# A change to a kernel

A Trainium2 kernel in raw Bass. Each change is traced through the code before it is run; then its result is given, and at the end why.

## The inputs

The reference program's inputs, by name, type and shape:

~~~text
L0_attn_x: float32 [2, 2048, 256]
L0_attn_means: float32 [8, 256]
L0_attn_prompt_weight: float32 [16, 256]
L0_attn_x_proj_weight: float32 [64, 256]
L0_attn_dt_projs_weight: float32 [256, 32]
L0_attn_dt_projs_bias: float32 [256]
L0_attn_A_logs: float32 [256, 16]
L0_attn_Ds: float32 [256]
L0_ffn_w_gate: float32 [256, 8]
L0_ffn_w1: float32 [8, 256, 512]
L0_ffn_w3: float32 [8, 256, 512]
L0_ffn_w2: float32 [8, 512, 256]
~~~

## The kernel

This version passes the check below. Parts that the changes do not touch are left out, as marked.

~~~python
from contextlib import ExitStack
import concourse.bass as bass
from concourse import mybir
F32 = mybir.dt.float32
U32 = mybir.dt.uint32
I32 = mybir.dt.int32
ALU = mybir.AluOpType
ACT = mybir.ActivationFunctionType
AX = mybir.AxisListType.X
P = 128
BATCH, LEN, D = 2, 2048, 256
TOK = BATCH * LEN
NT = TOK // P
KC = D // P
NB = 8
NS, DTR = 16, 32
NX = DTR + 2 * NS
E, H = 8, 512
HC = H // P
ROWW = D + 1
FT = (2 * TOK) // P + E - 1
FTP = FT + 1
CH = 512
NCH = TOK // CH
CPB = LEN // CH
TPC = CH // P
DG = 32
G = D // DG
NH = 4
RING = 4
SPI = G
SCAN_STEPS = (3, 4, 6, 7)
# ... lines 33 to 42 stand in the diff
    with ExitStack() as ctx:
        def sb(name, shape, dt=F32):
            return ctx.enter_context(nc.sbuf_tensor(name, shape, dt))
        def sem(name):
            return ctx.enter_context(nc.semaphore(name))
        def dram(name, shape):
            return nc.dram_tensor(name, shape, F32, kind="Internal").ap()
        xs_d = dram("xs_d", [TOK, D + 1])
# ... lines 51 to 68 stand in the diff
        whole = spare[:, 256:320].bitcast(I32)
        posf2 = spare[:, 320:384]
        prf = spare[:, 384:448].rearrange("p (a t) -> p a t", a=2)
        idp1 = spare[:, 448:480]
# ... lines 73 to 75 left out
        row = w2x[:, :].rearrange("p (t c) -> p t c", c=ROWW)
# ... lines 77 to 80 left out
        ids = sb("ids", [P, NT], U32)
        state = sb("state", [P, G * NH])
        keep = sb("keep", [P, NCH + 1])
# ... lines 84 to 95 stand in the diff
        ye = pool[:, 2560:3072].rearrange("p (s c) -> p s c", s=2)
        flat = ring[:, :, :, :].rearrange("p a b c -> p (a b c)")
        def prep_buffers(v, el1, osort):
# ... lines 99 to 105 left out
        ut = [v.rearrange("p (k c) -> p k c", k=KC) for v in (pool[:, 1032:2056], flat[:, 1032:2056], flat[:, 6144:7168])]
# ... lines 107 to 115 left out
        xin = ring[:, :, :, :].rearrange("p a b c -> p (a b c)").rearrange("p (t c) -> p t c", c=D)
        tmp = bc[:, :, :, :, :].rearrange("p a b c d -> p (a b c d)")
        room = [[tmp, 0, 2 * 2 * NH * CH], [late, 0, 4096]]
        def cut(n, parts=P):
            r = room[0] if room[0][1] + n <= room[0][2] else room[1]
            a = r[1]
            r[1] += n
            assert r[1] <= r[2]
            return r[0][0:parts, a:a + n]
# ... lines 125 to 131 stand in the diff
        lgT = cut(P)
        nat = cut(D * 3 + 64)
# ... lines 134 to 159 left out
        ct = cut(NB)
# ... lines 161 to 163 left out
        jt = cut(FTP, 1)
        ge = cut(FTP * NB, 1).rearrange("p (j k) -> p j k", k=NB)
        etf = cut(FTP, 1)
# ... lines 167 to 174 left out
        mrec = nat[0:NB, 3 * D + 1:3 * D + 2]
        pnat = cut(D, NS)
        xpnat = cut(D, NX)
# ... lines 178 to 184 stand in the diff
        fa = [ps("fa0", 512), ps("fa1", 512)]
        fb = [ps("fb0", 512), ps("fb1", 512)]
        pd = fb[1]
        pt = ps("pt", 512)
        py = ps("py", 512)
        pz = py
        rows_ps = [(fa[0][:, :], fb[0][:, :]), (pb[:, 0:512], pb[:, 512:1024])]
        x_ps = [fa[1][:, 0:CH // 2], fa[1][:, CH // 2:CH]]
# ... lines 193 to 209 stand in the diff
            eng.sem_inc(S["passed"], 1)
        def unit_index(chunk, g):
            return chunk * G + g
        def expert_turn(c, s):
            scans = len([m for m in SCAN_STEPS if m <= s])
            if isinstance(c, int) and c == 0:
                return s
            return c * (SPI + TPC) + (s + scans - TPC)
# ... lines 218 to 222 left out
        def landed(turn):
            return (turn + 2) * 16
        @block.sync
        def _(sp):
# ... lines 227 to 229 left out
            with sp.Fori(1, NCH // 2) as i:
                for h in range(2):
                    sp.wait_ge(x_sem[h], 16 * i)
                    apart(sp)
                    sp.dma_start(xin[:, bass.ds(8 * i + 4 * h, TPC), :],
                                 x_v[bass.ds(2 * i + h, 1), :, :, :].rearrange("o p j d -> (o p) j d")).then_inc(x_sem[h], 16)
# ... lines 236 to 242 stand in the diff
            xn_v = xn_d[0:TOK, :].rearrange("(q j p) d -> q p j d", p=P, j=TPC)
            for q in range(NCH):
                sp.wait_ge(S[f"ln_rows{q % 2}"], TPC * (q // 2 + 1))
                sp.dma_start(xn_v[q], row[:, TPC * q:TPC * q + TPC, 0:D]).then_inc(S["xn_put"], 16)
            xs_v = xs_d.rearrange("(q j p) c -> q p j c", p=P, j=TPC)
            def load_sorted(c):
                sp.wait_ge(S[f"xs_put{c // CPB}"], 16 * NT // BATCH)
                if c >= 2:
# ... lines 251 to 262 stand in the diff
                    sp.dma_start(dd_d[D * c + P * h:D * c + P * h + P, :],
                                 prep[c % 2]["dd"][h].rearrange("p k c -> p (k c)")).then_inc(S[f"dd_put{c % 2}{h}"], 16)
            def store_bc(c):
                sp.wait_ge(S["pr_xd"], c + 1)
# ... lines 267 to 272 stand in the diff
                    apart(sp)
                    sp.wait_ge(S["du_put"], unit_index(c, g) - 1)
                apart(sp)
# ... lines 276 to 278 left out
            def load_bc(c, parity, quarters=range(P // DG)):
                for q in quarters:
                    for r in range(2):
                        n = r * NS + NH * q
                        src = bc_d[bass.ds(c, 1), n:n + NH, :].rearrange("o n c -> o (n c)").to_broadcast([DG, NH * CH])
                        sp.dma_start(bc[DG * q:DG * q + DG, parity, r, :, :] if isinstance(parity, int) else
                                     bc[DG * q:DG * q + DG, bass.ds(parity, 1), r, :, :], src).then_inc(S["bc_in"], 16)
# ... lines 286 to 315 stand in the diff
                    load_bc(0, 0, [c - 2])
                if c == 3:
                    for h in range(KC):
# ... lines 319 to 335 stand in the diff
                        load_dd(c, s)
                    if s == 3:
                        if not isinstance(c, int):
                            sp.wait_ge(S["hc_done"], G * c)
                            apart(sp)
                        sp.wait_ge(S["bc_in"], 128 * (c + 1))
# ... lines 342 to 364 stand in the diff
            po.memset(ident[:, :], 0.0).then_inc(S["pool_step"], 1)
            po.memset(fold[:, :], 0.0).then_inc(S["pool_step"], 1)
            po.memset(tri, 1.0).then_inc(S["pool_step"], 1)
            po.wait_ge(S["pool_step"], 3)
# ... lines 369 to 392 left out
            po.wait_ge(S["ln_rows1"], NT // 2)
            po.wait_ge(S["pad_ready"], 1)
            po.dma_start(out[TOK:TOK + P, :], pad).then_inc(S["added"], 16)
            po.wait_ge(S["pos_ready"], 1)
            po.wait_ge(S["ln_rows0"], NT // 2)
# ... lines 398 to 430 stand in the diff
                    apart(po)
                po.wait_ge(S["added"], landed(turn - 1))
                apart(po)
                po.indirect_dma_start(out[:, :], bass.IndirectOffsetOnAxis(ap=meta.bitcast(U32)[:, slot, 0:1], axis=0),
                                      ye[:, parity, :], None, compute_op=ALU.add).then_inc(S["added"], 16)
            def add_scan(turn, c, n):
                po.wait_ge(S["yb_done"], c + 1)
                if not isinstance(c, int):
                    apart(po)
                po.wait_ge(S["added"], landed(turn - 1))
                apart(po)
                po.indirect_dma_start(out[:, :], bass.IndirectOffsetOnAxis(ap=idb[:, n:n + 1], axis=0), yb[:, n, :], None,
                                      compute_op=ALU.add).then_inc(S["added"], 16)
# ... lines 444 to 450 stand in the diff
                    for half in range(2):
                        states = slice(NH // 2 * half, NH // 2 * (half + 1))
                        c_rows = bc[:, 0, 1, states, :].rearrange("p n c -> p (n c)") if isinstance(c, int) else \
# ... lines 454 to 461 stand in the diff
            with po.Fori(1, NCH) as c:
# ... lines 463 to 470 stand in the diff
            po.wait_ge(S["added"], landed(REST_TURN + len(REST_ADDS) - 1))
        @block.scalar
# ... lines 473 to 482 stand in the diff
                for dst, src in group:
                    ac.dma_start(dst, src).then_inc(S[name], 16)
            ac.wait_ge(S["const_in"], 16 * CONST_LOADS)
            ac.wait_ge(S["norm_sq"], 1)
# ... lines 487 to 516 left out
            ac.wait_ge(S["const2_in"], 16 * CONST2_LOADS)
            ac.activation(aneg[:, :], aneg[:, :], ACT.Exp).then_inc(S["aneg_exp"], 1)
            def take_u(c):
                ac.wait_ge(S["pr_tr"], c + 1)
# ... lines 521 to 526 stand in the diff
                xd = prep[c % 2]["xd"]
                ac.wait_ge(S["pr_x"], c + 1)
                if c >= 2:
                    ac.wait_ge(S[f"bc_put{c % 2}"], 32 * (c // 2))
                    for h in range(KC):
                        ac.wait_ge(S[f"pr_dp{h}"], c - 1)
                ac.copy(xd, x_ps[c % 2]).then_inc(S["pr_xd"], 1)
# ... lines 534 to 549 left out
            def exps(c, g):
# ... lines 551 to 558 left out
                for n in range(NH):
                    ins = ac.activation(ring[:, g % RING, n, :], dd[:, g % 2, 0, :], ACT.Exp,
                                        scale=aneg[:, NH * g + n:NH * g + n + 1])
# ... lines 562 to 574 left out
            def hand_over(c):
# ... lines 576 to 579 left out
                ac.copy(yb[:, :, :].rearrange("p t c -> p (t c)"), ya[:, :, :].rearrange("p t c -> p (t c)")).then_inc(S["yb_done"], 1)
            def take_sum(c, g):
                u = unit_index(c, g)
                ac.wait_ge(S["sum_done"], u + 1)
# ... lines 584 to 602 stand in the diff
                ac.copy(xt[:, parity, :], bank[:, 0:D]).then_inc(S["xt_done"], 1)
            def tanh(j, parity):
                ac.wait_ge(S["a_done"], j + 1)
                ac.activation(sg[:, parity, :], fa[parity][:, :], ACT.Tanh, scale=0.5).then_inc(S["tanh_done"], 1)
# ... lines 607 to 665 left out
        def _(ve):
            chained = [0]
            def link(ins, base=0):
                chained[0] += 1
                ins.then_inc(S["chain"], 1)
# ... lines 671 to 677 stand in the diff
            link(ve.memset(keep[:, :], 1.0))
            ve.memset(keep[:, CPB:CPB + 1], 0.0).then_inc(S["dve_const"], 1)
            ve.wait_ge(S["const_in"], 16 * CONST_LOADS)
            ve.tensor_tensor_reduce(mjunk, mnat, mnat, 1.0, 0.0, ALU.mult, ALU.add, msum).then_inc(S["norm_sq"], 1)
# ... lines 682 to 687 left out
            with ve.Fori(0, NCH // 2) as i:
                base = i * LN_LINKS
                q8 = 2 * TPC * i
                for h in range(2):
                    ve.wait_ge(x_sem[h], 16 * (i + 1))
                    for t in range(TPC * h, TPC * h + TPC):
                        ins = ve.bn_stats(stats[:, t, :], xin[:, bass.ds(q8 + t, 1), :].rearrange("p o d -> p (o d)"))
                link(ins, base)
                apart(ve)
                for t in range(2 * TPC):
                    ins = ve.bn_aggr(mv[:, t, :], stats[:, t, :])
# ... lines 699 to 710 left out
                for t in range(TPC):
                    ve.tensor_scalar(row[:, bass.ds(q8 + t, 1), 0:D].rearrange("p o d -> p (o d)"),
                                     xin[:, bass.ds(q8 + t, 1), :].rearrange("p o d -> p (o d)"),
                                     mv[:, t, 0:1], rs[:, t:t + 1], ALU.subtract, ALU.mult).then_inc(S["ln_rows0"], 1)
            assert chained[0] - before_ln == LN_LINKS
# ... lines 716 to 734 stand in the diff
            def over_t(v):
                return v.rearrange("p (o k) -> p o k", o=1).to_broadcast([P, NT, NB])
# ... lines 737 to 754 left out
            half = NT * NB
# ... lines 756 to 798 left out
            link(ve.tensor_copy(whole, posf2))
            link(ve.tensor_scalar(whole, whole, P.bit_length() - 1, None, ALU.arith_shift_right))
# ... lines 801 to 811 stand in the diff
                link(ve.tensor_reduce(one, lo2, AX, ALU.add))
                link(ve.tensor_tensor(per_chunk[:, :].rearrange("p (b c) -> p b c", b=BATCH),
                                      one.rearrange("p (b o) -> p b o", o=1).to_broadcast([NB, BATCH, CPB]),
                                      c512.rearrange("p (b c) -> p b c", b=BATCH), ALU.subtract))
            def cluster_rows(c):
                if c >= 2:
                    ve.wait_ge(S["pr_x"], c - 1)
                if c:
                    ve.wait_ge(S["pr_os"], c)
# ... lines 821 to 842 stand in the diff
                ve.wait_ge(S["inv_step"], NGRP)
                link(ve.tensor_scalar(tab[:, :, 1], inv[:, 0, :], 0.0, padid, ALU.is_equal, ALU.mult))
                link(ve.scalar_tensor_tensor(tab.bitcast(U32)[:, :, 0], inv[:, 0, :], -1.0, tab[:, :, 1], ALU.add, ALU.add))
                ve.tensor_copy(tab[:, :, 1], inv[:, 1, :]).then_inc(S["tab_ready"], 1)
# ... lines 847 to 849 left out
            def prepare(c):
# ... lines 851 to 853 left out
                for h in range(KC):
                    ve.wait_ge(S["pr_ab"], KC * c + h + 1)
                    if c >= 2:
                        ve.wait_ge(S[f"dd_put{c % 2}{h}"], 16 * (c // 2))
                    ve.tensor_scalar(buf["dd"][h][:, 0, :], delta_ps[h][:, :], dtb[:, h:h + 1], 0.0, ALU.add,
# ... lines 859 to 867 stand in the diff
                    ve.wait_ge(S["pr_ln"], n + 1)
                    ve.wait_ge(S["pr_re"], n + 1)
                    ve.tensor_tensor(delta, delta, buf["el"][h], ALU.add).then_inc(S["pr_de"], 1)
# ... lines 871 to 873 left out
            def unit(c, g, parity):
                u = unit_index(c, g)
                ve.wait_ge(S["du_put"], u + 1)
                for half2 in range(2):
# ... lines 878 to 887 left out
                    for m in range(2):
                        n = 2 * half2 + m
                        r = ring[:, g % RING, n, :]
                        ve.tensor_tensor_scan(r, r, pb[:, CH * m:CH * m + CH], state[:, NH * g + n:NH * g + n + 1],
                                              ALU.mult, ALU.add).then_inc(S["scan_done"], 1)
                ve.wait_ge(S["scan_done"], 4 * u + 4)
                go_on = keep[:, c + 1:c + 2] if isinstance(c, int) else keep[:, bass.ds(c + 1, 1)]
# ... lines 895 to 907 stand in the diff
                s = sg[:, parity, :]
                ve.scalar_tensor_tensor(s, s, 1.0, fa[parity][:, :], ALU.add, ALU.mult).then_inc(S["s1_done"], 1)
                ve.wait_ge(S["s1_done"], j + 1)
                ve.wait_ge(S["b_done"], j + 1)
                ve.scalar_tensor_tensor(s, s, 0.5, fb[0][:, :], ALU.mult, ALU.mult).then_inc(S["silu_done"], 1)
# ... lines 913 to 924 left out
        def _(pe):
# ... lines 926 to 928 left out
            for k in range(KC):
# ... lines 930 to 934 left out
                for at in (0, NX):
                    ins = pe.matmul(pt[at:at + DTR, 192 + P * k:192 + P * k + P], dtnat[:, k, :], ident[:, :], start=True,
# ... lines 937 to 939 left out
            for k in range(KC):
                ins = pe.matmul(py[0:NB, 0:NS], mT[:, k, :], pT[:, k, :], start=(k == 0), stop=(k == KC - 1))
            ins.then_inc(S["ln_mm"], 2)
            pe.wait_ge(S["cp_ready"], 1)
            def turn_tokens(q):
# ... lines 945 to 947 left out
                for t in range(TPC):
                    pe.wait_ge(S[f"ln_rows{h}"], TPC * (q // 2) + t + 1)
                    for k, dst in enumerate((fa[h], fb[h])):
                        ins = pe.transpose(dst[:, P * t:P * t + P], row[:, TPC * q + t, P * k:P * k + P], ident[:, :])
# ... lines 952 to 975 left out
            def turn_rows(c):
                pe.wait_ge(S[f"xs_in{c % 2}"], 16 * (c // 2 + 1))
                if c == 0:
                    pe.wait_ge(S["ln_ev"], 2 * NCH)
                elif c == 1:
                    pe.wait_ge(S["ffn_pos_ready"], 1)
                else:
                    pe.wait_ge(S["pr_ut"], KC * (c - 1))
                for t in range(TPC):
                    for k in range(KC):
                        ins = pe.transpose(rows_ps[c % 2][k][:, P * t:P * t + P], prep[c % 2]["xsr"][:, t, P * k:P * k + P],
                                           ident[:, :])
                ins.then_inc(S["pr_tr"], 1)
            def project(c):
# ... lines 990 to 995 left out
                for k in range(KC + 1):
                    lhs, rhs = (xprojT[:, k, :], ut[c % 3][:, k, :]) if k < KC else (cpT[:, :], buf["osort"])
                    for to, tokens in halves:
                        ins = pe.matmul(x_ps[c % 2][to, :], lhs, rhs[:, tokens], start=(k == 0), stop=(k == KC),
                                        tile_position=(0, to.start))
                ins.then_inc(S["pr_x"], 1)
            def project_delta(c):
                pe.wait_ge(S["pr_xd"], c + 1)
                for turn, done in ((0, "pr_dh"), (1, "pr_dp")):
                    for h in range(KC):
                        n = (h + turn) % 2
                        at = NX * n
# ... lines 1008 to 1011 left out
                        pe.matmul(delta_ps[h][:, CH // 2 * n:CH // 2 * n + CH // 2], dtwT[at:at + DTR, P * h:P * h + P],
                                  prep[c % 2]["xd"][at:at + DTR, :], start=True, stop=True,
                                  tile_position=(at, 0)).then_inc(S[f"{done}{h}"], 1)
            def fold_states(c, g):
                u = unit_index(c, g)
# ... lines 1017 to 1026 stand in the diff
                pe.wait_ge(S["y1_done"], u + 1)
                if not (isinstance(c, int) and c == 0 and g == 0):
                    pe.wait_ge(S["ya_done"], u)
# ... lines 1030 to 1055 stand in the diff
                return pe.value_load(etab[0:1, bass.ds(j, 1)], min_val=0, max_val=E - 1)
            def up(j, parity, e):
                pe.wait_ge(S["xt_done"], j + 1)
                for w, dst, done in ((w1, fa[parity], S["a_done"]), (w3, fb[0], S["b_done"])):
                    if w is w3 and not (isinstance(j, int) and j == 0):
                        pe.wait_ge(S["silu_done"], j)
                    for k in range(KC):
                        ins = pe.matmul(dst[:, :], xt[:, parity, P * k:P * k + P],
                                        w[:, bass.ds(e * (KC * H) + H * k, H)], start=(k == 0), stop=(k == KC - 1))
                    ins.then_inc(done, 1)
            def turn_h(j, parity):
                pe.wait_ge(S["silu_done"], j + 1)
                for k in range(HC):
                    ins = pe.transpose(pt[:, P * k:P * k + P], sg[:, parity, P * k:P * k + P], ident[:, :])
                ins.then_inc(S["htr_done"], 1)
            def down(j, e):
                pe.wait_ge(S["ht_done"], j + 1)
                for k in range(HC):
                    ins = pe.matmul(py[:, 0:D], ht[:, P * k:P * k + P],
                                    w2[:, bass.ds(e * (HC * D) + D * k, D)], start=(k == 0), stop=(k == HC - 1))
                ins.then_inc(S["w2_done"], 1)
            pe.wait_ge(S["pr_de"], KC * NCH)
# ... lines 1078 to 1086 stand in the diff
                elif not (isinstance(c, int) and c == 0):
                    turn_y(c - 1, k + G - 3)
                if k >= 2:
# ... lines 1090 to 1093 left out
            def units_read(c, k):
                first = isinstance(c, int) and c == 0
# ... lines 1096 to 1099 left out
            def turn(c):
                e_down, e_up = expert_of(SPI * c), expert_of(SPI * c + 1)
                for s in range(SPI):
                    j = SPI * c + 1 + s
                    up(j, (s + 1) % 2, e_up)
                    e_next = expert_of(j + 1) if s + 1 < SPI else None
                    turn_h(j - 1, s % 2)
# ... lines 1107 to 1113 stand in the diff
                    down(j - 1, e_down)
                    e_down, e_up = e_up, e_next
            turn(0)
# ... lines 1117 to 1119 left out
            for j in REST:
# ... lines 1121 to 1126 left out
                if j + 1 < FT:
                    after_scan = j - REST[0] >= 3
                    if after_scan:
# ... lines 1130 to 1136 stand in the diff
                e_down, e_up = e_up, e_next
            pe.wait_ge(S["ht_done"], FT - 1)
            turn_h(FT - 1, (FT - 1) % 2)
            pe.wait_ge(S["ye_done"], FT)
# ... lines 1141 to 1155 left out
    for i, (shape, dtype) in enumerate(_OUTS):
# ... lines 1157 to 1162 left out
~~~

## The check

Each version is built for the chip and then run in the instruction-level simulator with its race detector on. The run must end, and the outputs must be finite and agree with the reference within bounds. A version can fail by a data race, a semaphore race, a deadlock, NaN or inf, wrong values, a read of memory that it has not written, or a refusal by the build. The simulator fills memory that was never written with NaN and refuses most reads of bytes that still belong to an earlier tile. The race detector takes semaphore waits and drains, with what follows from them, as order. Queue order serves between TensorE's matmuls and transposes, except in the row-tile case below; on another engine it does not order a compute instruction's write after an earlier compute instruction's read, whatever the distance. It also counts as data races, when nothing orders them, two engines on one PSUM bank and 32-partition quadrant, reads included; two matmuls from different row tiles of one tiling mode into one bank and quadrant; and two Pool instructions in which different Q7 cores both read or both write the same 16 partitions, the cores being counted from each operand's start partition. A wait on an engine's compute instruction covers its earlier compute instructions. Most reads of SBUF or PSUM bytes last written under another tensor's name are refused, padding included.

## Change 1, to the kernel above

~~~diff
--- before.py
+++ after.py
@@ -33,10 +33,10 @@
 REST_SCAN_STEPS = (1, 2, 3, 4)
 assert len(SCAN_STEPS) == TPC and SCAN_STEPS[-1] == SPI - 1
 REST = range(SPI * NCH + 1, FT)
-CONST_LOADS, CONST2_LOADS = 5, 7
+CONST_LOADS, CONST2_LOADS = 6, 6
 GRP = 8
 NGRP = 2 * NT // GRP
-HELD = E // 2
+HOT = 3
 EPS_LN, EPS_NORM = 1e-5, 1e-12
 BIG = 3.0e38
 def program(nc, x_in, means_in, prompt_in, xproj_in, dtw_in, dtb_in, alog_in, ds_in, gate_in, w1_in, w3_in, w2_in, out):
@@ -51,18 +51,17 @@
         xn_d = dram("xn_d", [TOK + P, D])
         bc_d = dram("bc_d", [NCH, 2 * NS, CH])
         dd_d = dram("dd_d", [NCH * D, 2 * CH])
+        u_d = dram("u_d", [NCH * D, CH])
         ring = sb("ring", [P, RING, NH, CH])
         bc = sb("bc", [P, 2, 2, NH, CH])
         late = sb("late", [P, 2 * 2 * CH + 2 * TPC * D])
         dd = late[:, 0:2048].rearrange("p (s r c) -> p s r c", s=2, r=2)
         w1 = sb("w1", [P, E * KC * H])
         w3 = sb("w3", [P, E * KC * H])
-        held = w1[:, HELD * KC * H:E * KC * H]
-        oh_b = [w3[:, g * GRP * 2 * FTP:(g + 1) * GRP * 2 * FTP].rearrange("p (t a j) -> p t a j", t=GRP, a=2)
-                for g in range(NGRP - 1)] + [held[:, 0:GRP * 2 * FTP].rearrange("p (t a j) -> p t a j", t=GRP, a=2)]
-        oh_a = [held[:, (h + 2) * GRP * P - P * GRP // 2:(h + 3) * GRP * P - P * GRP // 2].rearrange("p (t j) -> p t j", t=GRP)
-                for h in range(2)]
-        spare = held[:, 3584:4096]
+        oh_b = [w3[:, h * GRP * 2 * FTP:(h + 1) * GRP * 2 * FTP].rearrange("p (t a j) -> p t a j", t=GRP, a=2)
+                for h in range(HOT)]
+        oh_a = [w3[:, 3456 + h * GRP * P:3456 + (h + 1) * GRP * P].rearrange("p (t j) -> p t j", t=GRP) for h in range(HOT)]
+        spare = w3[:, 6528:7040]
         iota128 = spare[:, 0:P]
         low = spare[:, 128:192]
         high = spare[:, 192:256]
@@ -84,12 +83,14 @@
         aneg = sb("aneg", [P, G * NH])
         ident = sb("ident", [P, P])
         fold = sb("fold", [P, DG])
+        skip = sb("skip", [DG, D])
         y1 = sb("y1", [P, P])
         meta = sb("meta", [P, SPI, 2])
         tab = sb("tab", [P, FTP, 2])
         etab = sb("etab", [1, FTP], I32)
         pool = sb("pool", [P, 5128])
-        xr = pool[:, 0:512].rearrange("p (s c) -> p s c", s=2)
+        xr = [pool[:, at:at + D] for at in (0, 256, 3072, 3328)]
+        ug = pool[0:DG, 3584:4608].rearrange("p (s c) -> p s c", s=2)
         xt = pool[:, 512:1024].rearrange("p (s c) -> p s c", s=2)
         sg = pool[:, 1024:2048].rearrange("p (s c) -> p s c", s=2)
         ht = pool[:, 2048:2560]
@@ -125,7 +126,7 @@
         xnT = cut(2 * KC * CH).rearrange("p (s k c) -> p s k c", s=2, k=KC)
         lg = cut(NT * 16).rearrange("p (t c) -> p t c", c=16)
         pad = cut(D)
-        dsb = cut(D)
+        dcol = cut(G, DG)
         ones = cut(2 * NB * NT)
         tri = cut(P)
         wg = cut(KC * DG).rearrange("p (k c) -> p k c", k=KC)
@@ -178,7 +179,6 @@
         dtnat = cut(KC * DTR).rearrange("p (k r) -> p k r", k=KC)
         mT = cut(KC * NB).rearrange("p (k r) -> p k r", k=KC)
         pT = cut(KC * NS).rearrange("p (k r) -> p k r", k=KC)
-        skip = pool[:, 5128 - TPC * D:5128].rearrange("p (t c) -> p t c", c=D)
         def ps(name, cols):
             return ctx.enter_context(nc.psum_tensor(name, [P, cols], F32))
         pb = ps("pb", 1024)
@@ -193,17 +193,18 @@
         inv = py[:, 0:2 * FTP].rearrange("p (a j) -> p a j", a=2)
         delta_ps = [fb[1], pt]
         names = """passed x_in0 x_in1 const_in const2_in pad_ready xn_put w13_in w2_in ln_stats ln_var ln_sd ln_rows0 ln_rows1
-        ln_tr ln_ev ln_mm ln_lgt ln_back acc_ready acc_put pool_const dve_const small_tr small_cp cp_ready norm_sq
+        ln_tr ln_ev ln_mm ln_lgt ln_back skip_ready acc_put pool_const dve_const small_tr small_cp cp_ready norm_sq
         norm_sqrt norm_ready sqrt_v sqrt_done chain masks_ready ranks_ready gap_ready exp_gap probs_ready pos_ready
-        ffn_pos_ready pool_step xs_put0 xs_put1 oh_a_done oh_e_done oh_i_done oh_b_done inv_step tab_ready aneg_exp xs_in0 xs_in1 pr_tr pr_ut pr_os pr_x
+        ffn_pos_ready pool_step xs_put0 xs_put1 oh_a_done oh_e_done oh_b_done oh_p_done inv_step tab_ready aneg_exp xs_in0 xs_in1 pr_tr pr_ut pr_os pr_x
         pr_xd pr_dp0 pr_dp1 pr_dh0 pr_dh1 pr_ab pr_ex pr_ln pr_de pr_du bc_put0 bc_put1 dd_put00 dd_put01 dd_put10
-        dd_put11 pr_ids pr_re bc_in dd_in0 dd_in1 exp_done du_put dbu_done scan_done h_ready hc_done sum_done y1_done
-        ytr_done ya_done yb_done idb_done meta_in0 meta_in1 xr_in0 xr_in1 xtr_done xt_done a_done b_done tanh_done s1_done silu_done
+        dd_put11 u_put0 u_put1 u_put2 ug_in0 ug_in1 pr_ids pr_re bc_in dd_in0 dd_in1 exp_done du_put dbu_done scan_done h_ready hc_done sum_done y1_done
+        ytr_done ya_done yb_done idb_done meta_in0 meta_in1 xr_in0 xr_in1 xr_in2 xr_in3 xtr_done xt_done a_done b_done tanh_done s1_done silu_done
         htr_done ht_done w2_done ye_done added""".split()
         S = {n: sem(n) for n in names}
         x_sem = [S["x_in0"], S["x_in1"]]
         dd_in = [S["dd_in0"], S["dd_in1"]]
-        xr_in = [S["xr_in0"], S["xr_in1"]]
+        xr_in = [S[f"xr_in{k}"] for k in range(4)]
+        ug_in = [S["ug_in0"], S["ug_in1"]]
         meta_in = [S["meta_in0"], S["meta_in1"]]
         block = ctx.enter_context(nc.Block())
         def apart(eng):
@@ -236,7 +237,11 @@
             def load_up(e, w, src):
                 sp.dma_start(w[:, e * KC * H:(e + 1) * KC * H].rearrange("p (k h) -> p k h", k=KC),
                              src[e].rearrange("(k p) h -> p k h", p=P)).then_inc(S["w13_in"], 16)
-            for e in range(HELD):
+            acc_v = out[0:TOK, :].rearrange("(q j p) d -> q p j d", p=P, j=TPC)
+            for q in range(NCH):
+                sp.wait_ge(x_sem[q % 2], 16 * (q // 2 + 1))
+                sp.dma_start(acc_v[q], xin[:, TPC * q:TPC * q + TPC, :]).then_inc(S["acc_put"], 16)
+            for e in range(E):
                 load_up(e, w1, w1_in)
             sp.wait_ge(S["pad_ready"], 1)
             sp.dma_start(xn_d[TOK:TOK + P, :], pad).then_inc(S["xn_put"], 16)
@@ -251,12 +256,9 @@
                     sp.wait_ge(S["pr_tr"], c - 1)
                     sp.wait_ge(S["pr_ids"], c - 1)
                 sp.dma_start(prep[c % 2]["xsr"], xs_v[c]).then_inc(S[f"xs_in{c % 2}"], 16)
-            acc_v = out[0:TOK, :].rearrange("(q j p) d -> q p j d", p=P, j=TPC)
-            for q in range(NCH):
-                if q == NCH // 2:
-                    load_sorted(0)
-                sp.wait_ge(S["acc_ready"], q + 2)
-                sp.dma_start(acc_v[q], xin[:, TPC * q:TPC * q + TPC, :]).then_inc(S["acc_put"], 16)
+            def store_u(c):
+                sp.wait_ge(S["pr_ut"], KC * (c + 1))
+                sp.dma_start(u_d[D * c:D * c + D, :].rearrange("(k p) t -> p k t", p=P), ut[c % 3]).then_inc(S[f"u_put{c % 3}"], 16)
             def store_dd(c):
                 for h in range(KC):
                     sp.wait_ge(S["pr_du"], KC * c + h + 1)
@@ -267,6 +269,11 @@
                 for n in range(2):
                     sp.dma_start(bc_d[c][:, CH // 2 * n:CH // 2 * n + CH // 2],
                                  prep[c % 2]["xd"][NX * n + DTR:NX * n + NX, :]).then_inc(S[f"bc_put{c % 2}"], 16)
+            def load_u(c, g):
+                if not (isinstance(c, int) and c == 0 and g < 2):
+                    sp.wait_ge(S["sum_done"], unit_index(c, g) - 1)
+                    apart(sp)
+                sp.dma_start(ug[:, g % 2, :], u_d[bass.ds(unit_index(c, g) * DG, DG), :]).then_inc(ug_in[g % 2], 16)
             def load_dd(c, g):
                 if not (isinstance(c, int) and c == 0 and g < 2):
                     sp.wait_ge(S["exp_done"], unit_index(c, g) - 1)
@@ -286,30 +293,35 @@
             def load_down(e):
                 sp.dma_start(w2[:, e * HC * D:(e + 1) * HC * D].rearrange("p (k d) -> p k d", k=HC),
                              w2_in[e].rearrange("(k p) d -> p k d", p=P)).then_inc(S["w2_in"], 16)
+            load_sorted(0)
             sp.wait_ge(S["acc_put"], 16 * NCH)
+            sp.wait_ge(S["ln_rows0"], NT // 2)
+            sp.wait_ge(S["ln_rows1"], NT // 2)
             load_sorted(1)
             def load_meta(j, slot, parity):
                 sp.dma_start(meta[:, slot, :], tab[:, bass.ds(j, 1), :].rearrange("p o c -> p (o c)")).then_inc(meta_in[parity], 16)
             load_sorted(2)
+            store_u(0)
             store_bc(0)
             for c in range(NCH):
                 if c + 3 < NCH:
                     load_sorted(c + 3)
                 if c + 1 < NCH:
+                    store_u(c + 1)
                     store_bc(c + 1)
                 store_dd(c)
                 if c == 0:
                     for h in range(2):
                         sp.wait_ge(S[f"xs_put{h}"], 16 * NT // BATCH)
                     sp.wait_ge(S["xn_put"], 16 * (NCH + 1))
-                if c < NCH // 2:
-                    for e in (2 * c, 2 * c + 1):
-                        load_down(e)
-                else:
-                    if c == NCH // 2:
-                        sp.wait_ge(S["inv_step"], NGRP)
-                    for e in (2 * c - NCH, 2 * c - NCH + 1):
-                        load_up(e, w3, w3_in)
+                    sp.wait_ge(S["inv_step"], NGRP)
+                    sp.wait_ge(S["tab_ready"], 1)
+                    for j in range(4):
+                        if j >= 2:
+                            sp.wait_ge(meta_in[j % 2], 16)
+                        load_meta(j, j, j % 2)
+                load_down(c)
+                load_up(c, w3, w3_in)
                 if c == 2:
                     sp.wait_ge(S["bc_put0"], 32)
                 if 2 <= c < 2 + P // DG:
@@ -319,17 +331,14 @@
                         sp.wait_ge(S[f"dd_put0{h}"], 16)
                     load_dd(0, 0)
                     load_dd(0, 1)
-            sp.wait_ge(S["tab_ready"], 1)
-            for e in range(HELD, E):
-                load_up(e, w1, w1_in)
-            for j in range(4):
-                if j >= 2:
-                    sp.wait_ge(meta_in[j % 2], 16)
-                load_meta(j, j, j % 2)
             for n in range(KC * 2):
                 sp.wait_ge(S[f"dd_put{n // 2}{n % 2}"], 16 * NCH // 2)
             for n in range(2):
                 sp.wait_ge(S[f"bc_put{n}"], 32 * NCH // 2)
+            for n in range(3):
+                sp.wait_ge(S[f"u_put{n}"], 16 * ((NCH - 1 - n) // 3 + 1))
+            load_u(0, 0)
+            load_u(0, 1)
             def turn(c):
                 for s in range(SPI):
                     if not (isinstance(c, int) and s < 2):
@@ -342,23 +351,25 @@
                         if not isinstance(c, int):
                             apart(sp)
                     j = SPI * c + 1 + s
-                    sp.wait_ge(S["xtr_done"], j + 1)
+                    sp.wait_ge(S["xtr_done"], j + 2)
                     if not isinstance(c, int):
                         apart(sp)
-                    sp.wait_ge(meta_in[s % 2], 16 * (SPI // 2 * c + (s + 2) // 2 + 1))
+                    sp.wait_ge(meta_in[(s + 1) % 2], 16 * (SPI // 2 * c + (s + 3) // 2 + 1))
                     if not isinstance(c, int):
                         apart(sp)
-                    load_meta(j + 3, (s + 4) % SPI, s % 2)
+                    load_meta(j + 4, (s + 5) % SPI, (s + 1) % 2)
+                    if not (isinstance(c, int) and s < 2):
+                        load_u(c, s)
                     if 3 <= s < 3 + P // DG:
                         load_bc((c + 1) % NCH, (c + 1) % 2, [s - 3])
             turn(0)
             with sp.Fori(1, NCH) as c:
                 turn(c)
             for j in REST:
-                if j + 3 < FT:
-                    sp.wait_ge(S["xtr_done"], j + 1)
-                    sp.wait_ge(meta_in[(j + 3) % 2], 16 * ((j + 1) // 2 + 1))
-                    load_meta(j + 3, (j + 3) % SPI, (j + 3) % 2)
+                if j + 4 < FT:
+                    sp.wait_ge(S["xtr_done"], j + 2)
+                    sp.wait_ge(meta_in[j % 2], 16 * ((j + 2) // 2 + 1))
+                    load_meta(j + 4, (j + 4) % SPI, j % 2)
             sp.wait_ge(S["bc_in"], 128 * (NCH + 1))
         @block.gpsimd
         def _(po):
@@ -398,33 +409,26 @@
             po.wait_ge(S["pool_const"], 3)
             for t in range(NT):
                 scatter(xs_d, pos_a, t, S[f"xs_put{t // (NT // BATCH)}"])
-            po.wait_ge(S["ffn_pos_ready"], 1)
-            po.wait_ge(S["pool_const"], 10)
-            for g in range(NGRP):
-                shape, at = [P, GRP, FTP], GRP * g % NT
-                po.wait_ge(S["oh_e_done"], g + 1)
-                po.tensor_tensor(oh_b[g][:, :, 0, :], oh_b[g][:, :, 1, :],
-                                 idp1[:, at:at + GRP].rearrange("p (t o) -> p t o", o=1).to_broadcast(shape),
-                                 ALU.mult).then_inc(S["oh_i_done"], 1)
-                po.wait_ge(S["oh_i_done"], g + 1)
-                po.tensor_tensor(oh_b[g][:, :, 1, :], oh_b[g][:, :, 1, :],
-                                 prf[:, g * GRP // NT, at:at + GRP].rearrange("p (t o) -> p t o", o=1).to_broadcast(shape),
-                                 ALU.mult).then_inc(S["oh_b_done"], 1)
-            def gather(j, slot, parity):
-                po.wait_ge(meta_in[parity], 16 * (j // 2 + 1) if isinstance(j, int) else 8 * j + (16 if parity == 0 else 8))
-                if not isinstance(j, int):
+            def gather(j, slot):
+                fixed = isinstance(j, int)
+                po.wait_ge(meta_in[slot % 2], 16 * (j // 2 + 1) if fixed else 8 * j + (16 if slot % 2 == 0 else 8))
+                if not fixed:
                     apart(po)
-                if not isinstance(j, int) or j >= 2:
-                    po.wait_ge(S["xtr_done"], j - 1)
-                if not isinstance(j, int):
+                if not fixed or j >= 4:
+                    po.wait_ge(S["xtr_done"], j - 3)
+                if not fixed:
                     apart(po)
-                po.indirect_dma_start(xr[:, parity, :], None, xn_d[:, :],
-                                      bass.IndirectOffsetOnAxis(ap=meta.bitcast(U32)[:, slot, 0:1], axis=0)).then_inc(xr_in[parity], 16)
+                po.indirect_dma_start(xr[slot % 4], None, xn_d[:, :],
+                                      bass.IndirectOffsetOnAxis(ap=meta.bitcast(U32)[:, slot, 0:1], axis=0)).then_inc(xr_in[slot % 4], 16)
             po.wait_ge(S["xn_put"], 16 * (NCH + 1))
             po.wait_ge(S["pr_tr"], NCH - 1)
             po.wait_ge(S["pr_ids"], NCH - 1)
-            for j in range(3):
-                gather(j, j, j % 2)
+            gather(0, 0)
+            gather(1, 1)
+            for h in range(KC):
+                po.wait_ge(S[f"dd_put0{h}"], 16 * NCH // 2)
+            gather(2, 2)
+            gather(3, 3)
             def add_expert(turn, j, slot, parity):
                 po.wait_ge(S["ye_done"], j + 2)
                 if not isinstance(j, int):
@@ -444,7 +448,9 @@
             po.wait_ge(S["acc_put"], 16 * NCH)
             def turn(c):
                 for s in range(SPI):
-                    gather(SPI * c + 3 + s, (s + 3) % SPI, (s + 1) % 2)
+                    gather(SPI * c + 4 + s, (s + 4) % SPI)
+                    if s in SCAN_STEPS and not isinstance(c, int):
+                        add_scan(expert_turn(c, s) - 1, c - 1, SCAN_STEPS.index(s))
                     po.wait_ge(S["h_ready"], unit_index(c, s) + 1)
                     if not isinstance(c, int):
                         apart(po)
@@ -454,8 +460,6 @@
                             bc[:, bass.ds(c % 2, 1), 1, states, :].rearrange("p o n c -> p (o n c)")
                         r = ring[:, s % RING, states, :].rearrange("p n c -> p (n c)")
                         ins = po.tensor_tensor(r, r, c_rows, ALU.mult)
-                        if half == 0 and s in SCAN_STEPS and not isinstance(c, int):
-                            add_scan(expert_turn(c, s) - 1, c - 1, SCAN_STEPS.index(s))
                     ins.then_inc(S["hc_done"], 1)
                     add_expert(expert_turn(c, s), SPI * c + s, s, s % 2)
             turn(0)
@@ -463,8 +467,8 @@
                 turn(c)
             for i, (kind, n) in enumerate(REST_ADDS):
                 if kind == "expert":
-                    if n + 3 < FT:
-                        gather(n + 3, (n + 3) % SPI, (n + 3) % 2)
+                    if n + 4 < FT:
+                        gather(n + 4, (n + 4) % SPI)
                     add_expert(REST_TURN + i, n, n % SPI, n % 2)
                 else:
                     add_scan(REST_TURN + i, NCH - 1, n)
@@ -473,10 +477,10 @@
         def _(ac):
             for group, name in ((((mnat, means_in), (pnat, prompt_in), (xpnat, xproj_in),
                                   (dtnat, dtw_in.rearrange("(k p) r -> p k r", p=P)),
-                                  (wg[:, :, NB:2 * NB], gate_in.rearrange("(k p) e -> p k e", p=P))), "const_in"),
+                                  (wg[:, :, NB:2 * NB], gate_in.rearrange("(k p) e -> p k e", p=P)),
+                                  (dcol, ds_in.rearrange("(g p) -> p g", p=DG))), "const_in"),
                                 ((*((dtb[:, k:k + 1], dtb_in[P * k:P * k + P].rearrange("(p o) -> p o", o=1))
                                     for k in range(KC)),
-                                  (dsb, ds_in.rearrange("(o d) -> o d", o=1).to_broadcast([P, D])),
                                   *((aneg[DG * q:DG * q + DG, :].rearrange("p (g n) -> p g n", g=G),
                                      alog_in.rearrange("(g d) (q n) -> q d g n", d=DG, n=NH)[q])
                                     for q in range(P // DG))), "const2_in")):
@@ -521,6 +525,7 @@
                 if c >= 3:
                     ac.wait_ge(S["pr_x"], c - 2)
                     ac.wait_ge(S["pr_du"], KC * (c - 2))
+                    ac.wait_ge(S[f"u_put{c % 3}"], 16 * (c // 3))
                 for k in range(KC):
                     ac.copy(ut[c % 3][:, k, :], rows_ps[c % 2][k]).then_inc(S["pr_ut"], 1)
             def take_x(c):
@@ -584,19 +589,27 @@
                 if not (isinstance(c, int) and c == 0 and g == 0):
                     ac.wait_ge(S["ytr_done"], u)
                 ac.copy(y1[:, :], pz[:, 256:384]).then_inc(S["y1_done"], 1)
+            def weigh(g):
+                ac.wait_ge(S["oh_b_done"], g + 1)
+                for t in range(GRP):
+                    at = GRP * g + t
+                    ins = ac.activation(oh_b[g % HOT][:, t, 1, :], oh_b[g % HOT][:, t, 1, :], ACT.Copy,
+                                        scale=prf[:, at // NT, at % NT:at % NT + 1])
+                ins.then_inc(S["oh_p_done"], 1)
+            for g in range(NGRP - 2):
+                weigh(g)
             take_u(0)
+            weigh(NGRP - 2)
             take_x(0)
+            weigh(NGRP - 1)
             for c in range(NCH):
-                if 0 < c and c + 1 < NCH:
+                if c + 1 < NCH:
                     take_u(c + 1)
                 softplus_abs(c)
                 softplus_exp(c)
-                if 0 < c and c + 1 < NCH:
+                if c + 1 < NCH:
                     take_x(c + 1)
                 softplus_ln(c)
-                if c == 0:
-                    take_u(1)
-                    take_x(1)
             ac.wait_ge(S["aneg_exp"], 2)
             def evac_xt(j, parity, bank=pt):
                 ac.wait_ge(S["xtr_done"], j + 1)
@@ -671,7 +684,6 @@
                 ve.wait_ge(S["chain"], base + chained[0])
             ve.memset(wg[:, :, 2 * NB:DG], 0.0)
             ve.memset(pad, 0.0).then_inc(S["pad_ready"], 1)
-            ve.sem_inc(S["acc_ready"], 1)
             ve.memset(ones, 1.0)
             ve.memset(state[:, :], 0.0)
             ve.memset(cpT[:, :], 0.0)
@@ -716,19 +728,9 @@
             chained[0] = before_ln + LN_LINKS * (NCH // 2)
             ve.wait_ge(S["ln_rows0"], NT // 2)
             ve.engine_nop().then_inc(S["sqrt_v"], 1)
-            def start_sums(first, end):
-                before = chained[0]
-                with ve.Fori(first, end) as q:
-                    x_q = xin[:, bass.ds(TPC * q, TPC), :]
-                    ve.wait_ge(S["acc_ready"], q + 1)
-                    link(ve.tensor_tensor(skip, row[:, bass.ds(TPC * q, TPC), 0:D],
-                                          dsb.rearrange("p (o d) -> p o d", o=1).to_broadcast([P, TPC, D]), ALU.mult),
-                         q - first if first else q)
-                    ve.tensor_tensor(x_q, x_q, skip, ALU.add).then_inc(S["acc_ready"], 1)
-                chained[0] = before + end - first
-            ve.wait_ge(S["const2_in"], 16 * CONST2_LOADS)
-            ve.wait_ge(S["ln_rows1"], NT // 4)
-            start_sums(0, NCH // 2)
+            ve.tensor_tensor(skip[:, :].rearrange("p (g d) -> p g d", g=G),
+                             ident[0:DG, 0:DG].rearrange("p (o d) -> p o d", o=1).to_broadcast([DG, G, DG]),
+                             dcol.rearrange("p (g o) -> p g o", o=1).to_broadcast([DG, G, DG]), ALU.mult).then_inc(S["skip_ready"], 1)
             ve.wait_ge(S["ln_rows1"], NT // 2)
             def over_k(v):
                 return v.rearrange("p (t o) -> p t o", o=1).to_broadcast([P, NT, NB])
@@ -801,11 +803,6 @@
             link(ve.tensor_copy(high, whole))
             link(ve.scalar_tensor_tensor(low, high, -float(P), posf2, ALU.mult, ALU.add))
             ve.engine_nop().then_inc(S["ffn_pos_ready"], 1)
-            last = NB - 1
-            link(ve.tensor_tensor(ge[:, :, 0:last], jt.rearrange("p (j o) -> p j o", o=1).to_broadcast([1, FTP, last]),
-                                  ct[0:1, 0:last].rearrange("p (o k) -> p o k", o=1).to_broadcast([1, FTP, last]), ALU.is_ge))
-            link(ve.tensor_reduce(etf, ge[:, :, 0:last], AX, ALU.add))
-            link(ve.tensor_copy(etab[:, :], etf))
             diag = ident[0:NB, 0:NB].rearrange("p (o k) -> p o k", o=1).to_broadcast([NB, BATCH, NB])
             for src, at, one, per_chunk in ((ex, 0, lo1, lo_c), (cs, NT // BATCH - 1, hi1, hi_c)):
                 link(ve.tensor_tensor(lo2, src[0:NB, 0:half].rearrange("p (b k i) -> p b k i", **by_i)[:, :, :, at], diag, ALU.mult))
@@ -821,22 +818,22 @@
                 osort = prep[c % 2]["osort"]
                 link(ve.tensor_scalar(over, iota512[:, :], hi_c[:, c:c + 1], None, ALU.is_ge))
                 ve.scalar_tensor_tensor(osort, iota512[:, :], lo_c[:, c:c + 1], over, ALU.is_ge, ALU.subtract).then_inc(S["pr_os"], 1)
-            cluster_rows(0)
-            cluster_rows(1)
-            start_sums(NCH // 2, NCH)
-            ve.wait_ge(S["acc_ready"], NCH + 1)
             ve.wait_ge(S["aneg_exp"], 1)
             ve.tensor_scalar(aneg[:, :], aneg[:, :], -1.0, None, ALU.mult).then_inc(S["aneg_exp"], 1)
-            def tile_hot(g):
+            def one_hots(g):
+                at = GRP * g % NT
                 shape = [P, GRP, FTP]
-                ve.tensor_tensor(oh_b[g][:, :, 1, :], iota128[:, 0:FTP].rearrange("p (o j) -> p o j", o=1).to_broadcast(shape),
+                if g >= HOT:
+                    ve.wait_ge(S["inv_step"], g - HOT + 1)
+                ve.tensor_tensor(oh_b[g % HOT][:, :, 1, :], iota128[:, 0:FTP].rearrange("p (o j) -> p o j", o=1).to_broadcast(shape),
                                  high[:, GRP * g:GRP * g + GRP].rearrange("p (t o) -> p t o", o=1).to_broadcast(shape),
                                  ALU.is_equal).then_inc(S["oh_e_done"], 1)
-            def row_hot(g):
+                ve.wait_ge(S["oh_e_done"], g + 1)
+                ve.tensor_tensor(oh_b[g % HOT][:, :, 0, :], oh_b[g % HOT][:, :, 1, :],
+                                 idp1[:, at:at + GRP].rearrange("p (t o) -> p t o", o=1).to_broadcast(shape),
+                                 ALU.mult).then_inc(S["oh_b_done"], 1)
                 shape = [P, GRP, P]
-                if g >= 2:
-                    ve.wait_ge(S["inv_step"], g - 1)
-                ve.tensor_tensor(oh_a[g % 2], iota128.rearrange("p (o j) -> p o j", o=1).to_broadcast(shape),
+                ve.tensor_tensor(oh_a[g % HOT], iota128.rearrange("p (o j) -> p o j", o=1).to_broadcast(shape),
                                  low[:, GRP * g:GRP * g + GRP].rearrange("p (t o) -> p t o", o=1).to_broadcast(shape),
                                  ALU.is_equal).then_inc(S["oh_a_done"], 1)
             def slot_table():
@@ -859,9 +856,6 @@
                                      ALU.max).then_inc(S["pr_re"], 1)
                 if c + 2 < NCH:
                     cluster_rows(c + 2)
-                if 2 <= c <= NGRP // 2:
-                    row_hot(2 * c - 2)
-                    row_hot(2 * c - 1)
                 for h in range(KC):
                     n = KC * c + h
                     delta, du = buf["dd"][h][:, 0, :], buf["dd"][h][:, 1, :]
@@ -895,13 +889,18 @@
                 ve.tensor_scalar(state[:, NH * g:NH * g + NH], ring[:, g % RING, :, CH - 1], go_on, None,
                                  ALU.mult).then_inc(S["h_ready"], 1)
             for g in range(NGRP):
-                tile_hot(g)
-            for g in range(2):
-                row_hot(g)
+                one_hots(g)
+                if g in (4, 6):
+                    cluster_rows(g // 2 - 2)
+            last = NB - 1
+            link(ve.tensor_tensor(ge[:, :, 0:last], jt.rearrange("p (j o) -> p j o", o=1).to_broadcast([1, FTP, last]),
+                                  ct[0:1, 0:last].rearrange("p (o k) -> p o k", o=1).to_broadcast([1, FTP, last]), ALU.is_ge))
+            link(ve.tensor_reduce(etf, ge[:, :, 0:last], AX, ALU.add))
+            link(ve.tensor_copy(etab[:, :], etf))
             take_ids(0)
             for c in range(NCH):
                 prepare(c)
-                if c == NCH - 3:
+                if c == 0:
                     slot_table()
             def silu(j, parity):
                 ve.wait_ge(S["tanh_done"], j + 1)
@@ -1017,10 +1016,14 @@
                 pe.wait_ge(S["hc_done"], u + 1)
                 if not (isinstance(c, int) and c == 0 and g == 0):
                     pe.wait_ge(S["y1_done"], u)
+                pe.wait_ge(ug_in[g % 2], 16 * (c * (G // 2) + g // 2 + 1))
+                for q in range(TPC):
+                    pe.matmul(pz[DG * q:DG * q + DG, 256:384], skip[:, DG * g:DG * g + DG], ug[:, g % 2, P * q:P * q + P],
+                              start=True, stop=False, tile_position=(0, DG * q))
                 for n in range(NH):
                     for q in range(TPC):
                         ins = pe.matmul(pz[DG * q:DG * q + DG, 256:384], fold[:, :], ring[:, g % RING, n, P * q:P * q + P],
-                                        start=(n == 0), stop=(n == NH - 1), tile_position=(0, DG * q))
+                                        start=False, stop=(n == NH - 1), tile_position=(0, DG * q))
                 ins.then_inc(S["sum_done"], 1)
             def turn_y(c, g):
                 u = unit_index(c, g)
@@ -1030,26 +1033,26 @@
                 pe.transpose(pz[:, 384:512], y1[:, :], ident[:, :]).then_inc(S["ytr_done"], 1)
             def invert(g):
                 pe.wait_ge(S["oh_a_done"], g + 1)
-                pe.wait_ge(S["oh_b_done"], g + 1)
+                pe.wait_ge(S["oh_p_done"], g + 1)
                 for t in range(GRP):
-                    ins = pe.matmul(py[:, 0:2 * FTP], oh_a[g % 2][:, t, :], oh_b[g][:, t, :, :].rearrange("p a j -> p (a j)"),
+                    ins = pe.matmul(py[:, 0:2 * FTP], oh_a[g % HOT][:, t, :], oh_b[g % HOT][:, t, :, :].rearrange("p a j -> p (a j)"),
                                     start=(g == 0 and t == 0), stop=(g == NGRP - 1 and t == GRP - 1))
                 ins.then_inc(S["inv_step"], 1)
+            for g in range(NGRP - 2):
+                invert(g)
             turn_rows(0)
+            invert(NGRP - 2)
             for c in range(NCH):
                 project(c)
-                if 0 < c < NCH - 1:
+                if c == 0:
+                    invert(NGRP - 1)
+                if c < NCH - 1:
                     turn_rows(c + 1)
                 project_delta(c)
-                if c == 0:
-                    turn_rows(1)
-                if 0 < c <= NGRP // 2:
-                    invert(2 * c - 2)
-                    invert(2 * c - 1)
-            def turn_x(j, parity, landed, bank=pt):
-                pe.wait_ge(xr_in[parity], landed)
+            def turn_x(slot, landed, bank=pt):
+                pe.wait_ge(xr_in[slot], landed)
                 for k in range(KC):
-                    ins = pe.transpose(bank[:, P * k:P * k + P], xr[:, parity, P * k:P * k + P], ident[:, :])
+                    ins = pe.transpose(bank[:, P * k:P * k + P], xr[slot][:, P * k:P * k + P], ident[:, :])
                 ins.then_inc(S["xtr_done"], 1)
             def expert_of(j):
                 apart(pe)
@@ -1078,9 +1081,10 @@
             pe.wait_ge(S["pr_xd"], NCH)
             pe.wait_ge(S["w13_in"], 16 * 2 * E)
             pe.wait_ge(S["tab_ready"], 1)
-            turn_x(0, 0, 16)
+            pe.wait_ge(S["skip_ready"], 1)
+            turn_x(0, 16)
             up(0, 0, expert_of(0))
-            turn_x(1, 1, 16)
+            turn_x(1, 16)
             def fold_units(c, k):
                 if k >= 3:
                     turn_y(c, k - 3)
@@ -1107,7 +1111,7 @@
                     pe.wait_ge(S["ye_done"], j)
                     fold_units(c, s)
                     pe.wait_ge(S["ht_done"], j)
-                    turn_x(j + 1, s % 2, 16 * (SPI // 2 * c + (s + 2) // 2 + 1))
+                    turn_x((s + 2) % 4, 16 * (SPI // 4 * c + (s + 2) // 4 + 1))
                     units_read(c, s)
                     if isinstance(c, int) and s == 0:
                         pe.wait_ge(S["w2_in"], 16 * E)
@@ -1130,7 +1134,7 @@
                         pe.wait_ge(S["ya_done"], G * NCH)
                     else:
                         pe.wait_ge(S["ht_done"], j)
-                    turn_x(j + 1, (j + 1) % 2, 16 * ((j + 1) // 2 + 1), pd if after_scan else pt)
+                    turn_x((j + 1) % 4, 16 * ((j + 1) // 4 + 1), pd if after_scan else pt)
                 if j - REST[0] < 3:
                     units_read(NCH, j - REST[0])
                 down(j - 1, e_down)
~~~

### Trace

1. Hunks in order.
 - Constants: CONST_LOADS 6, CONST2_LOADS 6, HELD out, HOT=3.
 - Memory: u_d added; oh_b, oh_a and spare move into w3; skip becomes its own [32, 256] tensor; xr becomes four slots in `pool`; ug added at pool 3584:4608; dsb becomes dcol.
 - Semaphores: skip_ready, oh_p_done, u_put0..2, ug_in0..1, xr_in2..3 added; acc_ready and oh_i_done removed.
 - SP: acc stores come early, all w1 loads come early, store_u and load_u are added, inv_step/tab_ready waits and meta loads move into c == 0, and the steady meta load goes from j+3 to j+4.
 - Pool: one-hot products removed, gather uses four slots with distance 4, add_scan moves.
 - ScalarE: dcol load, u_put wait, weigh. VectorE: skip build, one_hots, slot_table after chunk 0. TensorE: skip matmuls in fold_states, inverts early, turn_x by slot.

2. Space in w3. FT = 64+8-1 = 71, FTP = 72. One oh_b is 8*2*72 = 1152 columns, and three end at 3456. Three oh_a of 1024 end at 6528. spare is 6528:7040. w3 has 8*2*512 = 8192 columns, so nothing overlaps. The w3 loads come after `sp.wait_ge(S["inv_step"], NGRP)` and tab_ready, by which the one-hots have been consumed.

3. Load counts. const_in has mnat, pnat, xpnat, dtnat, wg and dcol: 6. const2_in has 2 dtb and 4 aneg: 6. Both agree.

4. Do the one-hot hand-offs order each pair? VectorE writes half 1 (oh_e_done), waits, writes half 0 (oh_b_done). ScalarE waits oh_b_done g+1 and rescales half 1 in place, then oh_p_done. TensorE waits oh_a_done and oh_p_done. Reuse at g = 3 waits inv_step 1; at g = 7, inv_step 5. The furthest reuse wait is at g = 7: VectorE needs invert(4), which TensorE issues before turn_rows(0). That closes. The writer of idp1 and the VectorE wait that covers it are in omitted lines.

5. Could SP stall in chunk 0? It waits inv_step 8 and tab_ready after store_u(1), store_bc(1) and store_dd(0). invert(7) follows project(0); weigh(7) follows take_x(0). slot_table runs after prepare(0), and store_bc(1) needs take_x(1), issued after softplus_exp(0). cluster_rows(1) at g = 6 precedes prepare(0), so project(1) has its osort. No cycle shows there.

6. Skip matmuls: skip is [32, 32], ug is [32, 128], both at partitions 0:32, output in quadrant q of py. start=True clears only quadrant q of the bank, and the fold matmuls then add with start=False. All skip matmuls share row tile 0 with 32 rows; the fold matmuls use the full 128 rows. The quadrants' bits are set by the skip matmul, so the sum adds up. Columns 384:512 hold a finished transpose, whose data is kept when bits are cleared.

7. ug reuse: load_u(c, g) waits sum_done >= u-1, the increment of unit u-2. At c = 0, s = 2 it waits 1, which TensorE gives in step 2 of fold_units, before that step's turn_x. TensorE waits ug_in[g%2] >= 16*(4c + g//2 + 1): unit 0 gives 16, unit 2 gives 32, unit 63 gives 16*(28+3+1) = 512. Sound by itself.

8. Metadata. Which indices does SP load? The setup is `for j in range(4)` with `load_meta(j, j, j % 2)`: indices 0, 1, 2, 3. After it meta_in[0] = 32 and meta_in[1] = 32. The steady loop sets `j = SPI * c + 1 + s` and calls `load_meta(j + 4, (s + 5) % SPI, (s + 1) % 2)`. At c = 0, s = 0 that is index 5, slot 5, parity 1. At s = 1 it is index 6, slot 6, parity 0. The old line, j+3, gave index 4 at s = 0. Does any printed line now load index 4? The text from the setup through load_u(0, 1) and turn(c) is wholly printed between the hunks and the unchanged lines, and none does.

9. Does the wait arithmetic assume index 4? Loading index 6 at s = 1 waits meta_in[0] >= 16*(0 + (1+3)//2 + 1) = 48, that is indices 0, 2 and 4. Only 32 can be there, since the load at s = 0 adds to meta_in[1]. So SP stops at s = 1 whatever else happens.

10. Pool side: turn(0), s = 0 calls gather(4, 4). fixed is true, slot%2 = 0, so it waits meta_in[0] >= 16*(4//2 + 1) = 48. The value is 32. The next increment of meta_in[0] is SP's index 6, which stands behind SP's own wait for 48. Pool therefore never reaches `po.wait_ge(S["h_ready"], ...)` or its first tensor_tensor, and hc_done stays 0.

11. Can TensorE proceed past it? turn_x at step 0 uses slot 2 and xr_in[2] >= 16, met by gather(2, 2). At step 2, fold_states(0, 0) waits hc_done >= 1, never given. Every engine is then held. A later check of the tail confirms the intent: c = 7, s = 7 loads index 56+7+5 = 68, and REST starts at 65+4 = 69. Only index 4 is missing from the sequence.

12. Earlier events that might fail first. The acc stores read xin after x_sem; ring reuse waits acc_put 128 and both ln_rows at 32. ut reuse waits u_put: chunk 3 waits u_put0 >= 16. Gathers 2 and 3 write pool 3072:3584 after dd_put0 at 64; the exact split of prep[0] is in left-out lines. The dcol load has a strided last dimension, legal though inefficient, one descriptor per element. ACT.Copy with a [P, 1] scale is a normal operand of ScalarE.

13. Weighing. The missing load of tile 4 stops the run on every schedule: both the Pool wait for 48 and the SP wait for 48 sit on a semaphore that can only reach 32. The places with unseen lines (idp1, the prep[0] layout) are possible faults only. The forecast is a deadlock at the start of the main loop.

Verdict before the run: it deadlocks (chance of passing: 3 in 100).

### Result

The version was refused by the build.

~~~text
ValueError: Your last dimension for in_L0_attn_Ds_dram ap.ap=[[1, 32], [32, 8]] isn't contiguous! This results in O(n) DMAs for 1 element each. Fix or silence with `dma_start(..., allow_slow_non_contiguous=True)` or `with nc.allow_non_contiguous_dma(reason=...)`, which add [1, 1] padding
  line 1163, in kernel: program(nc, *args)
  line 476, in program: @block.scalar
  line 488, in _: ac.dma_start(dst, src).then_inc(S[name], 16)
~~~

## Trying a fix

The build refuses `in_L0_attn_Ds_dram` with access pattern `[[1, 32], [32, 8]]`: 32 partitions at step 1, then 8 elements at step 32. Change 1's added `ds_in.rearrange("(g p) -> p g", p=DG)` makes this load of `dcol`, and the last dimension must be contiguous unless the call or its context allows otherwise. `skip` needs only the diagonal, so each of 32 partitions can hold the contiguous 256-element row, multiplied by `ident` per group. The other printed loads in this group keep their former patterns.

One fault stands behind it, and possibly a second. Steps 8 to 10 found index 4 never loaded; the setup must add it after 32 on `meta_in[0]`. Also, `store_u(7)` reads `ut[1]`, flat columns 1032:2056, where the first `exps` writes `ring`, and `store_u(6)` reads `ut[0]` under `sg`. ScalarE's printed waits name no final `u_put` count, which its later writes may need.

~~~diff
--- before.py
+++ after.py
@@ -127,5 +127,5 @@
         lg = cut(NT * 16).rearrange("p (t c) -> p t c", c=16)
         pad = cut(D)
-        dcol = cut(G, DG)
+        dcol = cut(D, DG)
         ones = cut(2 * NB * NT)
         tri = cut(P)
@@ -317,7 +317,7 @@
                     sp.wait_ge(S["inv_step"], NGRP)
                     sp.wait_ge(S["tab_ready"], 1)
-                    for j in range(4):
+                    for j in range(5):
                         if j >= 2:
-                            sp.wait_ge(meta_in[j % 2], 16)
+                            sp.wait_ge(meta_in[j % 2], 16 * (j // 2))
                         load_meta(j, j, j % 2)
                 load_down(c)
@@ -479,5 +479,5 @@
                                   (dtnat, dtw_in.rearrange("(k p) r -> p k r", p=P)),
                                   (wg[:, :, NB:2 * NB], gate_in.rearrange("(k p) e -> p k e", p=P)),
-                                  (dcol, ds_in.rearrange("(g p) -> p g", p=DG))), "const_in"),
+                                  (dcol, ds_in.rearrange("(o d) -> o d", o=1).to_broadcast([DG, D]))), "const_in"),
                                 ((*((dtb[:, k:k + 1], dtb_in[P * k:P * k + P].rearrange("(p o) -> p o", o=1))
                                     for k in range(KC)),
@@ -612,4 +612,6 @@
                 softplus_ln(c)
             ac.wait_ge(S["aneg_exp"], 2)
+            for n in range(3):
+                ac.wait_ge(S[f"u_put{n}"], 16 * ((NCH - 1 - n) // 3 + 1))
             def evac_xt(j, parity, bank=pt):
                 ac.wait_ge(S["xtr_done"], j + 1)
@@ -731,5 +733,5 @@
             ve.tensor_tensor(skip[:, :].rearrange("p (g d) -> p g d", g=G),
                              ident[0:DG, 0:DG].rearrange("p (o d) -> p o d", o=1).to_broadcast([DG, G, DG]),
-                             dcol.rearrange("p (g o) -> p g o", o=1).to_broadcast([DG, G, DG]), ALU.mult).then_inc(S["skip_ready"], 1)
+                             dcol.rearrange("p (g d) -> p g d", g=G), ALU.mult).then_inc(S["skip_ready"], 1)
             ve.wait_ge(S["ln_rows1"], NT // 2)
             def over_k(v):
~~~

The load becomes one contiguous row broadcast to 32 partitions; `cut(D, DG)` takes the 256 columns that `dsb` had, and `const_in` stays at six loads. Index 4 brings `meta_in[0]` to 48, as both stalled waits require. The ScalarE waits ask for 48, 48 and 32, all supplied by stores already issued without its later work. The remaining risk is an early race over `ident`, `idp1` or PSUM whose waits are in left-out lines, or another bound in the new prefetch order. Chance of passing: 60 in 100.

The patched version passed the check.

The pass confirms that the build accepts the broadcast load and that the run ends with correct values; it was not run on a chip. The patch cures the refusal and keeps `skip` and the four-slot gather, at the price of 248 more `dcol` columns. The load of index 4 was not run apart from the rest. That the final `u_put` waits were needed is not proven either: parts of `exps` are left out.

## Why change 1 failed

The rule is the builder's own, known from its message: in a raw Bass kernel like this one, a DMA whose last dimension has several elements at a step above 1 is refused unless the call or its context allows it. Before the change the same input was loaded by rows, `ds_in.rearrange("(o d) -> o d", o=1).to_broadcast([P, D])`, whose last dimension is contiguous. The Trainium skill's DMA page presents such a pattern as a cost, one descriptor per element; it does not make the access illegal.

On a chip. The build refuses this version, so no program exists and nothing reaches a chip.

The trace in hindsight. Step 12 went wrong: "The dcol load has a strided last dimension, legal though inefficient, one descriptor per element." It saw the right line and knew the cost, but assumed without a check that the builder accepts it. Step 3 had only counted the loads. Step 12 also misstated a wait: SP waits for `NT // 2` = 16 on each of ln_rows0 and ln_rows1, not 32; this does not bear on the outcome. The printed neighbours gave the hint: `dtb` is loaded column by column with `"(p o) -> p o"`, and the `aneg` source keeps `n` contiguous.

The missing tile 4 of steps 8 to 10 recounts correctly: both stalled waits ask for a count that the setup and the loads behind them cannot supply. The patched version loads index 4. The deadlock without it is likely, but no version that lacked only this load was run. Step 13 ranked it first, although a build refusal comes before any run. "Every engine is then held" in step 11 was broader than its trace, which followed only SP, Pool and TensorE.

To carry over. When a change to a raw Bass kernel adds a DMA with a rearranged source, write out its [step, count] pairs: there a last dimension with several elements and a step above 1 is refused by this builder unless the call or its context allows it. Settle such build rules before ranking faults that need a run.
